# A change to a kernel

A Trainium2 kernel in raw Bass. Each change is traced through the code before it is run; then its result is given, and at the end why.

## The inputs

From the reference program:

~~~python
kernel_name = 'mk_gnn_preln_d4_gnn_r16_d17c29'
~~~

The reference program's inputs, by name, type and shape:

~~~text
x: float32 [6250, 256]
src: int32 [106250]
dst: int32 [106250]
edge_type_8: int32 [106250]
L0_gnn_Wq: float32 [256, 256]
L0_gnn_bq: float32 [256]
L0_gnn_Wk: float32 [256, 256]
L0_gnn_bk: float32 [256]
L0_gnn_Wv: float32 [256, 256]
L0_gnn_bv: float32 [256]
L1_gnn_W_in: float32 [256, 256]
L1_gnn_b_in: float32 [256]
L1_gnn_W_out: float32 [256, 256]
L1_gnn_b_out: float32 [256]
L1_gnn_W_ih: float32 [768, 512]
L1_gnn_b_ih: float32 [768]
L1_gnn_W_hh: float32 [768, 256]
L1_gnn_b_hh: float32 [768]
L2_gnn_weight: float32 [8, 256, 256]
L2_gnn_sl_w: float32 [256, 256]
L2_gnn_sl_b: float32 [256]
L3_gnn_W: float32 [256, 256]
L3_gnn_att_src: float32 [8, 32]
L3_gnn_att_dst: float32 [8, 32]
L3_gnn_bias: float32 [256]
L3_gnn_gamma: float32 [256]
L3_gnn_beta: float32 [256]
~~~

## The kernel

This version passes the check below. Parts that the changes do not touch are left out, as marked.

~~~python
from contextlib import ExitStack
import numpy as np
import concourse.bass as bass
from concourse import mybir
F32, I32, U8, BF16 = mybir.dt.float32, mybir.dt.int32, mybir.dt.uint8, mybir.dt.bfloat16
ALU, ACT, AX = mybir.AluOpType, mybir.ActivationFunctionType, mybir.AxisListType
DVE = mybir.EngineType.DVE
PE = mybir.EngineType.PE
P = 128
N, D, HEADS, DH, RELS, EDGES = 6250, 256, 8, 32, 8, 106250
TILES = 50
NP = TILES * P
COLS = 16 * -(-EDGES // (16 * P))
SLOTS = 880
GROUP = 8
RING = 16
ITERS = SLOTS // RING
# ... lines 18 to 20 left out
BIG = 1e38
# ... lines 22 to 25 left out
assert P * COLS + (TILES - 1) * (P - 1) < (SLOTS + 1) * P and SLOTS % RING == 0
class Chain:
# ... lines 28 to 39 left out
    def step(self, ins):
        ins.then_inc(self.sem, 1)
        self.n += 1
        return self.n
    def wait(self, n=None):
        self.eng.wait_ge(self.sem, self.base + (self.n if n is None else n))
    def then(self, ins):
        self.step(ins)
        self.wait()
# ... lines 49 to 51 left out
def build(nc, ctx, a, out):
# ... lines 53 to 58 left out
    def tile_rows(table, t, width=None):
        return table[bass.ds(t * P, P), :] if width is None else table[bass.ds(t * P, P), 0:width]
# ... lines 61 to 71 left out
    rows = sb("rows", [P, RING, ROW])
    oh = sb("oh", [P, 2, GROUP, P])
# ... lines 74 to 86 left out
    last = sb("last", [P, SLOTS])
# ... lines 88 to 96 left out
    idx = sb("idx", [P, RING], I32)
    idx2 = sb("idx2", [P, RING], I32)
    rdeg = sb("rdeg", [P, TILES])
    small = sb("small", [P, 64])
    psum = ctx.enter_context(nc.psum_tensor("psum", [P, 8, 512], F32))
    stage = sem("stage")
    ring = [sem(f"ring{b}") for b in range(RING)]
# ... lines 104 to 110 left out
    def prev(i, p, n=2):
        return n * i + p + 1
# ... lines 113 to 118 left out
    KEYS, EROWS = 1024, P * COLS // 1024
# ... lines 120 to 128 left out
    MASKS = 4
    mask = [kh[0:EROWS, 8 * KEYS + k * KEYS // 2:8 * KEYS + (k + 1) * KEYS // 2].bitcast(BF16) for k in range(MASKS)]
    PROWS = P - EROWS
# ... lines 132 to 157 left out
    def const_sync(sp):
        for to, name in ((u_dst, "dst"), (u_src, "src"), (u_typ, "typ")):
            sp.dma_start(to, a[name].rearrange("p c -> (p c)").rearrange("(r k) -> r k", k=KEYS)).then_inc(loaded, 16)
# ... lines 161 to 163 left out
    def const_gpsimd(pool):
        g = nc.gpsimd
        for b in range(RING):
            pool.dma_start(oh[:, 0, b, 0:8] if b < GROUP else oh[:, 1, b - GROUP, 0:8],
# ... lines 168 to 191 left out
        for b in range(RING):
# ... lines 193 to 197 left out
    def merge(c, to, of, d, flip=False, hi=None):
        v = nc.vector
        lo, hi = blocks(of, d)[:, :, 0], blocks(of, d)[:, :, 1] if hi is None else hi
        to_lo, to_hi = blocks(to, d)[:, :, 0], blocks(to, d)[:, :, 1]
        c.step(v.tensor_tensor(to_lo, lo, hi[:, :, ::-1] if flip else hi, ALU.min))
        c.then(v.tensor_tensor(to_hi, hi, lo[:, :, ::-1] if flip else lo, ALU.max))
# ... lines 204 to 207 left out
    def const_vector(dve):
# ... lines 209 to 240 left out
        c.then(v.tensor_tensor(idle, iota_row[0:PROWS, :].unsqueeze(1).to_broadcast([PROWS, PBLK, P]),
                               pad_f.unsqueeze(2).to_broadcast([PROWS, PBLK, P]), ALU.is_ge))
        c.step(v.tensor_scalar(idle_i, idle, 63.0, None, ALU.mult))
        c.then(v.tensor_copy(pads, tile1_pad_i.unsqueeze(2).to_broadcast([PROWS, PBLK, P])))
# ... lines 245 to 254 left out
        for k in range(FIRST_K + 1, LAST_K + 1):
# ... lines 256 to 260 left out
            merge(c, keys[1 - at], ps_cols(0), 1 << m, hi=upper(0, 1 << m))
# ... lines 262 to 267 left out
            merge(c, keys[1 - at], ps_cols(1), KEYS // 2, hi=upper(1, KEYS // 2))
# ... lines 269 to 273 left out
    def const_scalar(act):
        for m in range(PHASES):
            for half, d in enumerate((1 << m, KEYS // 2)):
                act.wait_ge(cols_turned, 2 * m + half + 1)
                nc.scalar.copy(upper(half, d), blocks(ps_cols(half), d)[:, :, 1]).then_inc(upper_kept, 1)
    SORTED = (sum(range(1, FIRST_K + 1)) + sum(range(FIRST_K + 1, LAST_K + 1)) + PHASES) % 2
    def const_tensor(pe):
        t = nc.tensor
        pe.wait_ge(consts, 11)
        for n in range(TILES - 1):
            pe.wait_ge(mask_ready, n + 1)
            for b in range(PBLK):
                mm = t.matmul(psum[:, 4, n:n + 1], mask[n % MASKS][:, b * P:(b + 1) * P], one_b[0:EROWS],
                              start=b == 0, stop=b == PBLK - 1)
            mm.then_inc(mask_used, 1)
        pe.wait_ge(cnt_ready, 1)
        by_row = tcount.rearrange("p (r b) -> p r b", b=PBLK)
        for b in range(PBLK):
            mm = t.matmul(psum[0:PROWS, 5, b:b + 1], by_row[:, :, b], ones[:, 0:1], start=True, stop=True)
        mm.then_inc(pads_ps, 1)
        at = sum(range(1, FIRST_K + 1)) % 2
        for m in range(PHASES):
            for half, stages in enumerate((1, m + 1)):
                at = (at + stages) % 2
                pe.wait_ge(cols_ready, 2 * m + half + 1)
                for b in range(PBLK):
                    mm = t.transpose(ps_cols(half)[:, b * P:(b + 1) * P], keys[at][:, b * P:(b + 1) * P], ident[:, :])
                mm.then_inc(cols_turned, 1)
# ... lines 302 to 326 left out
    def reload_vector(dve):
# ... lines 328 to 348 left out
        c.then(v.tensor_copy(last[:, :].rearrange("p (g s) -> p g s", s=GROUP), by_slot(6)))
    def reload_tensor(pe):
        def turn_blocks(bank, of):
            for s in range(GROUP):
                mm = nc.tensor.transpose(psum[:, bank + s // 4, (s % 4) * P:(s % 4 + 1) * P], of(s), ident[:, :])
            return mm
# ... lines 355 to 379 left out
    def tile_loop(eng, lo, step, count=None):
        def both(i, final=False):
# ... lines 382 to 390 left out
    def stream(sp, lo, table, outputs, used):
        def load(i, p):
            sp.wait_ge(used, prev(i, p))
            sp.dma_start(xb[p], tile_rows(table, 2 * (i - lo) + p)).then_inc(x_in[p], 16)
        def step(i, p, more):
            if more:
                load(i + 1, p)
            outputs(i, p)
# ... lines 399 to 418 left out
    def turn(pe, i, p):
        pe.wait_ge(norm_ready, now(i, p))
        for k in range(2):
            mm = nc.tensor.transpose(psum[:, p, k * P:(k + 1) * P], nb[p][:, k * P:(k + 1) * P], ident[:, :])
        mm.then_inc(turn_ps, 1)
# ... lines 424 to 426 left out
    def project(to, p, w, width, at, size, bias=None):
        for k in range(2):
            mm = nc.tensor.matmul(to, ht[p][:, k * P:(k + 1) * P], w[:, k * width + at:k * width + at + size],
                                  start=k == 0, stop=bias is None and k == 1)
        if bias is not None:
            mm = nc.tensor.matmul(to, ones[0:1, :], bias, start=False, stop=True)
        return mm
    def load_weights(sp, *pairs):
        for to, of in pairs:
            sp.dma_start(to, of).then_inc(weights_sem, 16)
# ... lines 437 to 451 left out
    def l0_vector(dve):
# ... lines 453 to 459 left out
        def step(i, p, ni, np_):
            if ni is not None:
                prepare(ni, np_)
            dve.wait_ge(proj_ps, now(i, p))
            nc.vector.tensor_copy(kh3[:, bass.ds(2 * i + p, 1), 0:D].rearrange("p a f -> p (a f)"),
                                  psum[:, 4 + p, 0:D]).then_inc(dve_evac, 1)
        prepare(0, 0)
        tile_loop(dve, 0, step, 2 * 3)
    def l0_scalar(act):
# ... lines 469 to 471 left out
        def step(i, p, ni, np_):
            if ni is not None:
                prepare(ni, np_)
            act.wait_ge(qv_ps, now(i, p))
            act.wait_ge(out_a[p], 16 * (i + 1))
            nc.scalar.mul(qv[p][:, 0:D], psum[:, 2 + p, 0:D], scale_q)
            nc.scalar.copy(qv[p][:, D:], psum[:, 2 + p, D:2 * D]).then_inc(a_ready, 1)
        prepare(0, 0)
        tile_loop(act, 0, step)
    def l0_tensor(pe):
        def step(i, p, ni, np_):
            pe.wait_ge(ht_ready, now(i, p))
            pe.wait_ge(a_ready, prev(i, p))
            project(psum[:, 2 + p, :], p, wts, W0, 0, 2 * D, brow[:, 0:2 * D]).then_inc(qv_ps, 1)
            if ni is not None:
                turn(pe, ni, np_)
            pe.wait_ge(dve_evac, prev(i, p))
            project(psum[:, 4 + p, 0:D], p, wts, W0, 2 * D, D, brow[:, 2 * D:3 * D]).then_inc(proj_ps, 1)
# ... lines 490 to 497 left out
    oh_ready, agg_done, acc_done = sem("oh_ready"), sem("agg_done"), sem("acc_done")
    def fetch_indices(pool, j, s0, h, table_idx):
        pool.wait_ge(ring[h * GROUP + GROUP - 1], landed(j - 1))
        nc.gpsimd.tensor_copy(idx[:, h * GROUP:(h + 1) * GROUP],
                              table_idx[:, bass.ds(s0 + h * GROUP, GROUP)]).then_inc(idx_ready, 1)
        pool.wait_ge(idx_ready, 2 * j + h + 1)
    def gather(pool, j, b, table, width):
        pool.wait_ge(agg_done, prev(j, b, RING))
        waited(pool)
        nc.gpsimd.indirect_dma_start(rows[:, b, 0:width], None, table,
                                     bass.IndirectOffsetOnAxis(idx[:, b:b + 1], 0)).then_inc(ring[b], 16)
    def slot_tiles(engine, s0, count=RING):
        _, tiles = nc.values_load_multi_w_load_instructions(
            tile_i[0:1, bass.ds(s0, count)], engines=[engine], min_val=0, max_val=TILES - 1,
# ... lines 512 to 518 stand in the diff
            ALU.is_equal).then_inc(oh_ready, 1)
    def aggregate(pe, j, b, at, width, banks=(6, 7)):
        pe.wait_ge(acc_done, now(j, b - len(banks), RING))
        nc.tensor.matmul(psum[:, banks[b % len(banks)], 0:width], oh[:, b // GROUP, b % GROUP],
                         rows[:, b, at:at + width], start=True, stop=True).then_inc(agg_done, 1)
    def accumulate(dve, j, b, tile, width, banks=(6, 7)):
        dve.wait_ge(agg_done, now(j, b, RING))
        dve.wait_ge(acc_done, now(j, b - 1, RING))
        to = acc3[:, bass.ds(tile, 1), 0:width].rearrange("p a f -> p (a f)")
        nc.vector.tensor_tensor(to, to, psum[:, banks[b % len(banks)], 0:width], ALU.add).then_inc(acc_done, 1)
    oht_ps, oht_sb, oht16_sb, wide_ready = sem("oht_ps"), sem("oht_sb"), sem("oht16_sb"), sem("wide_ready")
    key_ps, pair_used = sem("key_ps"), sem("pair_used")
    score_ready, score_ps, seg_ready = sem("score_ready"), sem("score_ps"), sem("seg_ready")
    scan_ready, back_ps, best_ready = sem("scan_ready"), sem("back_ps"), sem("best_ready")
    best_ps, max_ready, max_ps = sem("best_ps"), sem("max_ready"), sem("max_ps")
# ... lines 534 to 536 left out
    def att_place(*shape, part=P, count=2):
        size = int(np.prod(shape))
        at = att_at[0]
        att_at[0] += count * size
        assert att_at[0] <= wts.shape[1]
        return [wts[0:part, at + k * size:at + (k + 1) * size] for k in range(count)]
    att_at = [0]
    GH = GROUP * HEADS
    score = att_place(GH)
    shift = att_place(GH)
    BESTW, TOPW = GROUP * (HEADS + 1), 9 * HEADS
    best3 = att_place(3 * BESTW)
    best = [b[:, 0:BESTW] for b in best3]
    seg = att_place(P, part=GH)
    run = att_place(P, part=GH)
    pen = att_place(GROUP)
    mark = att_place(9 * HEADS + 1)
    found, ahead = att_place(9 * HEADS), att_place(9 * HEADS)
    both3 = att_place(3 * 2 * TOPW)
    top, halves = [b[:, 0:TOPW] for b in both3], [b[:, TOPW:2 * TOPW] for b in both3]
    pair2 = att_place(2 * HEADS)
    edge_half, edge_sum = att_place(2 * GH), att_place(2 * GH)
    mold = att_place(HEADS)
    alpha = att_place(HEADS)
    def hs(ap):
        return ap.rearrange("p (h s) -> p h s", s=GROUP)
    def sh(ap):
        return ap.rearrange("p (s h) -> p s h", h=HEADS)
    def one_hot_place():
        at = att_at[0]
        att_at[0] += GROUP * P
        assert att_at[0] <= wts.shape[1]
        return wts[:, at:at + GROUP * P].bitcast(BF16).rearrange("p (h g e) -> p h g e", h=2, g=GROUP)
    oh16, oht16 = one_hot_place(), one_hot_place()
# ... lines 571 to 580 stand in the diff
            step = c.then if k == 0 else (lambda ins: ins)
            last_one = step(v.tensor_tensor(rest, x, upper_half(x), ALU.subtract))
        return last_one
    def h9(ap):
        return ap.rearrange("p (h s) -> p h s", s=GROUP + 1)
    ps_turn = psum[:, 0, :].bitcast(BF16)
# ... lines 587 to 595 stand in the diff
        hi = lo + ITERS - 1
        banks = (1, 5, 6, 7)
        def steps(step, j, final=False):
            step(j, 0, j, 1)
            step(j, 1, None if final else j + 1, 0)
        def slot(j, h):
            return (j - lo) * RING + h * GROUP
        def on_gpsimd(pool):
            for j in range(lo, lo + ITERS):
                for h in range(2):
                    fetch_indices(pool, j, (j - lo) * RING, h, src_i)
                    for b in range(h * GROUP, (h + 1) * GROUP):
                        gather(pool, j, b, table, width)
        def turn_hot(pe, j, h):
            i = j - shift_j
            pe.wait_ge(oh_ready, 2 * j + h + 1)
            pe.wait_ge(oht16_sb, now(i, h - 1))
            for b in range(GROUP):
                mm = nc.tensor.transpose(ps_turn[:, b * P:(b + 1) * P], oh16[:, h, b], ident16)
            mm.then_inc(oht_ps, 1)
        def keys_of(pe, j, h, q, tiles):
            i = j - shift_j
            pe.wait_ge(oht_sb, now(i, h))
            pe.wait_ge(pair_used, now(i, 4 * h + q - 2, 8))
            for b in range(2):
                tile = kh3[:, bass.ds(tiles[2 * q + b], 1), 0:D].rearrange("p a f -> p (a f)")
                mm = nc.tensor.matmul(ps_pair(q)[:, b * D:(b + 1) * D], oht[:, h, 2 * q + b], tile,
                                      start=True, stop=True)
            mm.then_inc(key_ps, 1)
        def turn_scores(pe, j, h):
            pe.wait_ge(score_ready, now(j - shift_j, h))
            waited(pe, "pe")
            nc.tensor.transpose(ps_score, score[h], ident[:, :]).then_inc(score_ps, 1)
        def turn_back(pe, j, h):
            pe.wait_ge(scan_ready, now(j - shift_j, h))
            waited(pe, "pe")
            nc.tensor.transpose(ps_back, run[h], ident[0:GH, 0:GH]).then_inc(back_ps, 1)
# ... lines 633 to 641 stand in the diff
            if not dot:
# ... lines 643 to 655 stand in the diff
            for s in slots:
                if s % 2 == 0:
                    pe.wait_ge(msg_ready, now(j - shift_j, 4 * h + s // 2, 8))
                aggregate(pe, j, h * GROUP + s, vat, ACCW, banks)
        def tensor_step(pe, j, h, jn, hn):
# ... lines 661 to 673 stand in the diff
            if more and not dot:
                turn_scores(pe, jn, hn)
            sums_of(pe, j, h, range(2, 4))
            if more and dot:
                keys_of(pe, jn, hn, 3, tiles)
            if more and not dot:
                turn_back(pe, jn, hn)
            sums_of(pe, j, h, range(4, 8))
            if more and dot:
                turn_scores(pe, jn, hn)
                turn_back(pe, jn, hn)
        def on_tensor(pe):
            turn_hot(pe, lo, 0)
            if dot:
# ... lines 688 to 692 left out
            for j in range(lo, hi):
                steps(lambda *a: tensor_step(pe, *a), j)
            steps(lambda *a: tensor_step(pe, *a), hi, True)
        def keep_turned(act, j, h):
            i = j - shift_j
            act.wait_ge(oht_ps, now(i, h))
            act.wait_ge(max_ps, prev(i, h))
            if dot:
                act.wait_ge(key_ps, prev(i, 4 * h + 3, 8))
                nc.scalar.copy(oht[:, h].rearrange("p g e -> p (g e)"), ps_turn).then_inc(oht_sb, 1)
            nc.scalar.copy(oht16[:, h].rearrange("p g e -> p (g e)"), ps_turn).then_inc(oht16_sb, 1)
        def widen(act, j, h):
            act.wait_ge(oh_ready, 2 * j + h + 1)
            act.wait_ge(agg_done, prev(j, h * GROUP + GROUP - 1, RING))
            nc.scalar.copy(oh[:, h].rearrange("p g e -> p (g e)"),
                           oh16[:, h].rearrange("p g e -> p (g e)")).then_inc(wide_ready, 1)
        def marks_of(act, j, h):
# ... lines 710 to 716 stand in the diff
                          -BIG).then_inc(mark_ready, 1)
        def fetch_halves(act, j, h):
            act.wait_ge(shifted, prev(j - shift_j, h))
            tiles = slot_tiles(mybir.EngineType.Activation, slot(j, h), GROUP)
            for s in range(GROUP):
                ins = nc.scalar.copy(
                    both3[h].rearrange("p (k b h s) -> p k b h s", k=3, b=2, s=GROUP + 1)[:, :, 1, :, s + 1],
                    adst_parts[:, :, bass.ds(tiles[s], 1), :].rearrange("p k a f -> p k (a f)"))
            ins.then_inc(halves_set, 1)
        def scalar_step(act, j, h, jn, hn):
            i = j - shift_j
            if not dot:
                tiles = slot_tiles(mybir.EngineType.Activation, slot(j, h), GROUP)
            if jn is not None:
                keep_turned(act, jn, hn)
# ... lines 732 to 734 left out
            nc.scalar.activation(rows[:, h * GROUP:(h + 1) * GROUP, vat + D:vat + ACCW], sh(shift[h]),
                                 ACT.Exp).then_inc(weight_ready, 1)
            if jn is not None:
                widen(act, jn, hn)
                marks_of(act, jn, hn)
                if not dot:
                    fetch_halves(act, jn, hn)
            if not dot:
                for s in range(GROUP):
                    act.wait_ge(kept, (j - lo) * RING + h * GROUP + s + 1)
                    nc.scalar.copy(m3[:, bass.ds(tiles[s], 1), :].rearrange("p a f -> p (a f)"),
                                   h9(top[h])[:, :, s + 1]).then_inc(kept, 1)
        def on_scalar(act):
            if not dot:
# ... lines 749 to 752 left out
            if not dot:
                fetch_halves(act, lo, 0)
            for j in range(lo, hi):
                steps(lambda *a: scalar_step(act, *a), j)
            steps(lambda *a: scalar_step(act, *a), hi, True)
        def group_rows(h):
            return rows[:, h * GROUP:(h + 1) * GROUP, :]
        def multiply_keys(dve, j, h, q):
            for b in range(2):
                dve.wait_ge(ring[h * GROUP + 2 * q + b], landed(j))
            dve.wait_ge(key_ps, now(j - shift_j, 4 * h + q, 8))
# ... lines 764 to 766 left out
        def sum_scores(dve, j, h):
            dve.wait_ge(pair_used, now(j - shift_j, 4 * h + 3, 8))
            nc.vector.tensor_reduce(score[h].rearrange("p (h s) -> p s h", s=GROUP),
                                    group_rows(h)[:, :, 0:D].rearrange("p s (h d) -> p s h d", h=HEADS),
                                    axis=AX.X, op=ALU.add).then_inc(score_ready, 1)
        def source_scores(dve, c, j, h):
            for b in range(GROUP):
                dve.wait_ge(ring[h * GROUP + b], landed(j))
            nc.vector.tensor_copy(score[h].rearrange("p (h s) -> p s h", s=GROUP),
                                  group_rows(h)[:, :, D:ACCW]).then_inc(score_ready, 1)
        def scan_scores(dve, c, j, h):
            i = j - shift_j
# ... lines 779 to 785 stand in the diff
            c.then(nc.vector.tensor_tensor(hs(best[h][:, 0:GH]), hs(ps_back),
                                           lastg.unsqueeze(1).to_broadcast([P, HEADS, GROUP]), ALU.mult))
            parts = [best3[h][:, k * BESTW:(k + 1) * BESTW] for k in range(3)]
            split(c, nc.vector, parts, GH).then_inc(best_ready, 1)
# ... lines 790 to 798 stand in the diff
            c.then(v.tensor_tensor_scan(ahead[h], mark[h][:, 0:9 * HEADS], found[h], -BIG, ALU.add, ALU.max))
            c.then(v.tensor_tensor_scan(top[h][:, ::-1], mark[h][:, 1:9 * HEADS + 1][:, ::-1], ahead[h][:, ::-1],
                                        -BIG, ALU.add, ALU.max))
            split(c, v, [both3[h][:, 2 * k * TOPW:(2 * k + 1) * TOPW] for k in range(3)], TOPW).then_inc(max_ready, 1)
            old, new = h9(found[h])[:, :, 0], h9(top[h])[:, :, 0]
            if not dot:
                dve.wait_ge(halves_set, 2 * (j - lo) + h + 1)
                half = h9(halves[h])[:, :, 1]
                c.step(v.tensor_tensor(pair2[h][:, 0:HEADS], old, half, ALU.add))
                c.then(v.tensor_tensor(pair2[h][:, HEADS:], new, half, ALU.add))
                c.then(v.scalar_tensor_tensor(pair2[h], pair2[h], 0.2, pair2[h], ALU.mult, ALU.max))
                old, new = pair2[h][:, 0:HEADS], pair2[h][:, HEADS:]
            v.tensor_tensor(mold[h], old, new, ALU.subtract).then_inc(fall_ready, 1)
        def shift_scores(dve, c, j, h):
# ... lines 813 to 822 stand in the diff
                                   ALU.add))
            c.then(v.tensor_tensor(sums[:, 1], part[:, :, 0], part[:, :, 1], ALU.add))
            c.then(v.scalar_tensor_tensor(edge_sum[h], edge_sum[h], 0.2, edge_sum[h], ALU.mult, ALU.max))
            v.tensor_tensor(shift[h], edge_sum[h][:, 0:GH], edge_sum[h][:, GH:], ALU.subtract).then_inc(shifted, 1)
        def lower_sums(dve, c, j, h, tile):
            v = nc.vector
            dve.wait_ge(alpha_ready, now(j - shift_j, h))
            acc0 = acc3[:, bass.ds(tile, 1), :].rearrange("p a f -> p (a f)")
            dve.wait_ge(acc_done, now(j, h * GROUP - 1, RING))
            c.step(v.tensor_tensor(acc0[:, 0:D].rearrange("p (h d) -> p h d", h=HEADS),
                                   acc0[:, 0:D].rearrange("p (h d) -> p h d", h=HEADS),
                                   alpha[h].unsqueeze(2).to_broadcast([P, HEADS, DH]), ALU.mult))
            c.step(v.tensor_tensor(acc0[:, D:ACCW], acc0[:, D:ACCW], alpha[h], ALU.mult))
        def weigh_values(dve, j, h, q):
            if q == 0:
                dve.wait_ge(weight_ready, now(j - shift_j, h))
            val = group_rows(h)[:, 2 * q:2 * q + 2, vat:vat + D].rearrange("p s (h d) -> p s h d", h=HEADS)
            wgt = group_rows(h)[:, 2 * q:2 * q + 2, vat + D:vat + ACCW]
            nc.vector.tensor_tensor(val, val, wgt.unsqueeze(3).to_broadcast([P, 2, HEADS, DH]),
                                    ALU.mult).then_inc(msg_ready, 1)
        def vector_step(dve, c, j, h, jn, hn, first=False):
            more = jn is not None
            back = 0 if first else 4
            tiles = slot_tiles(DVE, slot(j, h) - back, GROUP + back)
            def add_before(slots):
                for s in slots:
                    b = h * GROUP - 4 + s
# ... lines 850 to 858 stand in the diff
            shift_scores(dve, c, j, h)
            lower_sums(dve, c, j, h, tiles[back])
            weigh_values(dve, j, h, 0)
            if more and not dot:
                source_scores(dve, c, jn, hn)
            for q in range(1, 4):
                weigh_values(dve, j, h, q)
            c.wait()
            if dot:
                for s in range(4):
                    if more:
                        multiply_keys(dve, jn, hn, s)
# ... lines 871 to 876 stand in the diff
                add(1)
                if more:
# ... lines 879 to 884 stand in the diff
        def on_vector(dve):
            v, c = nc.vector, v_own.bind(dve)
            if dot:
                dve.wait_ge(sums_clear, 1)
            else:
                c.step(v.memset(acc[:, :], 0.0))
            for h in range(2):
                c.step(v.memset(h9(mark[h][:, 0:9 * HEADS])[:, :, 0], -BIG))
                c.step(v.memset(mark[h][:, 9 * HEADS:], -BIG))
                c.step(v.memset(best3[h][:, BESTW:], 0.0))
# ... lines 895 to 900 stand in the diff
                sum_scores(dve, lo, 0)
            else:
                source_scores(dve, c, lo, 0)
            scan_scores(dve, c, lo, 0)
            vector_step(dve, c, lo, 0, lo, 1, first=True)
            vector_step(dve, c, lo, 1, lo + 1, 0)
            for j in range(lo + 1, hi):
                steps(lambda *a: vector_step(dve, c, *a), j)
            steps(lambda *a: vector_step(dve, c, *a), hi, True)
            dve.wait_ge(acc_done, now(hi, RING - 1, RING))
# ... lines 911 to 914 left out
    def l0e_sync(sp):
        def outputs(i, p):
# ... lines 917 to 920 left out
            sp.dma_start(tile_rows(h1_tab, t),
                         kh3[:, bass.ds(t, 1), 0:D].rearrange("p a f -> p (a f)")).then_inc(out_b[p], 16)
# ... lines 923 to 926 left out
    def l0e_vector(dve):
        v, c = nc.vector, v_own.bind(dve)
        def prepare(i, p):
            total = acc3[:, bass.ds(2 * (i - TI) + p, 1), :].rearrange("p a f -> p (a f)")
# ... lines 931 to 933 left out
            c.then(v.tensor_tensor(x1b[p].rearrange("p (h d) -> p h d", h=HEADS),
                                   total[:, 0:D].rearrange("p (h d) -> p h d", h=HEADS),
                                   zinv[p].unsqueeze(2).to_broadcast([P, HEADS, DH]), ALU.mult))
# ... lines 937 to 940 left out
        def step(i, p, ni, np_):
            if ni is not None:
                prepare(ni, np_)
            normalise(dve, c, i, p, x1b)
            dve.wait_ge(norm_ready, now(i, p))
            v.tensor_scalar_max(kh3[:, bass.ds(2 * (i - TI) + p, 1), 0:D].rearrange("p a f -> p (a f)"), nb[p],
                                0.0).then_inc(b_ready, 1)
# ... lines 948 to 950 left out
    def l0e_scalar(act):
        root(act, TI, 0)
        tile_loop(act, TI, lambda i, p, ni, np_: ni is not None and root(act, ni, np_))
# ... lines 954 to 964 left out
    USES = RING // TABLES
    same = oht
    K1 = ITERS
    def l1_gpsimd(pool):
        pool.wait_ge(ones_set, 1)
        with pool.Fori(K1, K1 + ITERS) as j:
            i = j - K1
            for h in range(2):
                fetch_indices(pool, j, i * RING, h, src_i)
                for b in range(h * GROUP, (h + 1) * GROUP):
                    gather(pool, j, b, h1_tab, D)
                for b in range(h * GROUP, (h + 1) * GROUP):
                    k, n = b % TABLES, b // TABLES
                    pool.wait_ge(out_sb, now(i, b, RING))
# ... lines 979 to 981 left out
                    nc.gpsimd.indirect_dma_start(
                        src_sum[k], bass.IndirectOffsetOnAxis(idx2[:, b:b + 1], 0),
# ... lines 984 to 986 left out
    def l1_vector(dve):
# ... lines 988 to 992 left out
        with dve.Fori(K1, K1 + ITERS) as j:
            i = j - K1
            c.enter(i, 2 * (GROUP + 2))
            s0 = i * RING
            tiles = slot_tiles(DVE, s0)
            for h in range(2):
                one_hots(dve, j, s0, h)
                for q in range(2):
                    dve.wait_ge(out_ps, prev(i, h * GROUP + 4 * q + 3, RING))
                v.tensor_copy(srcb[h], src_f[:, bass.ds(s0 + h * GROUP, GROUP)]).then_inc(srcb_ready, 1)
                dve.wait_ge(srcb_ready, now(i, h))
                for q in range(2):
                    dve.wait_ge(row_ps, now(i, 2 * h + q, 4))
                    v.tensor_tensor(same[:, h, 4 * q:4 * q + 4], psum[:, q, :].rearrange("p (g e) -> p g e", g=4),
                                    srcb[h][:, 4 * q:4 * q + 4].unsqueeze(2).to_broadcast([P, 4, P]),
# ... lines 1008 to 1022 left out
        dve.wait_ge(acc_done, now(K1 + ITERS - 1, RING - 1, RING))
    def l1_scalar(act):
        act.wait_ge(ones_set, 1)
        with act.Fori(K1, K1 + ITERS) as j:
            i = j - K1
            for h in range(2):
                for q in range(2):
                    act.wait_ge(merged_ps, now(i, 2 * h + q, 4))
                    nc.scalar.copy(merged[:, h, 4 * q:4 * q + 4].rearrange("p g e -> p (g e)"),
                                   psum[:, 2 + q, :]).then_inc(merged_sb, 1)
                for b in range(h * GROUP, (h + 1) * GROUP):
                    act.wait_ge(out_ps, now(i, b, RING))
                    act.wait_ge(table_done[b % TABLES], ZEROED + 16 * ((i - 1) * USES + b // TABLES + 1))
                    nc.scalar.copy(rows[:, b, OUT_AT:OUT_AT + KHW], psum[:, 4 + b % 2, 0:KHW]).then_inc(out_sb, 1)
    def l1_tensor(pe):
        t = nc.tensor
        pe.wait_ge(ones_set, 1)
        with pe.Fori(K1, K1 + ITERS) as j:
            i = j - K1
            tiles = slot_tiles(PE, i * RING)
            for h in range(2):
                pe.wait_ge(srcb_ready, now(i, h))
                for q in range(2):
                    pe.wait_ge(same_ready, now(i, 2 * h + q - 2, 4))
                    for b in range(4):
                        mm = t.matmul(psum[:, q, b * P:(b + 1) * P],
                                      srcb[h][:, 4 * q + b:4 * q + b + 1].to_broadcast([P, P]), ident[:, :],
                                      start=True, stop=True)
                    mm.then_inc(row_ps, 1)
                pe.wait_ge(oh_ready, 2 * j + h + 1)
                for q in range(2):
                    pe.wait_ge(same_ready, now(i, 2 * h + q, 4))
                    pe.wait_ge(merged_sb, now(i, 2 * h + q - 2, 4))
                    for b in range(4):
                        mm = t.matmul(psum[:, 2 + q, b * P:(b + 1) * P], oh[:, h, 4 * q + b],
                                      same[:, h, 4 * q + b], start=True, stop=True)
                    mm.then_inc(merged_ps, 1)
                for b in range(GROUP):
# ... lines 1061 to 1063 left out
                    pe.wait_ge(out_sb, now(i, n - 2, RING))
                    tile = kh3[:, bass.ds(tiles[n], 1), :].rearrange("p a f -> p (a f)")
# ... lines 1066 to 1076 left out
    oh_flat, place[0] = oh[:, :, :, :].rearrange("p h g e -> p (h g e)"), 0
# ... lines 1078 to 1088 left out
    def gru_sync(sp):
# ... lines 1090 to 1094 left out
        def load_sums(i, p):
            sp.wait_ge(pre_ready, prev(i, p))
# ... lines 1097 to 1116 left out
    def gru_vector(dve):
        v, c = nc.vector, v_own.bind(dve)
        def prepare(i, p):
            t = 2 * i + p
            total = acc3[:, bass.ds(t, 1), :].rearrange("p a f -> p (a f)")
# ... lines 1122 to 1131 left out
            c.step(v.tensor_copy(rdeg[:, bass.ds(t, 1)], cinv[p][:, 0:1]))
            v.tensor_scalar(gin[p], total[:, 0:D], cinv[p][:, 0:1], None, ALU.mult)
            v.tensor_scalar(gout[p], part[0][:, 0:D], cinv[p][:, 1:2], None, ALU.mult)
            v.tensor_copy(gh[p], kh3[:, bass.ds(t, 1), 0:D].rearrange("p a f -> p (a f)")).then_inc(pre_ready, 1)
        def step(i, p, ni, np_):
            if ni is not None:
                prepare(ni, np_)
            dve.wait_ge(pre_ready, now(i, p))
            dve.wait_ge(gx_in[p], 16 * (i + 1))
            c.step(v.tensor_tensor(gx[p], gx[p], gh[p], ALU.add))
            dve.wait_ge(gate_sb, now(i, p))
            dve.wait_ge(cand_ps, now(i, p))
            c.then(v.tensor_tensor(gate[p][:, 0:D], gate[p][:, 0:D], psum[:, 5 + 2 * p, D:2 * D], ALU.mult))
            v.tensor_tensor(gate[p][:, 0:D], gate[p][:, 0:D], psum[:, 5 + 2 * p, 0:D], ALU.add).then_inc(new_ready, 1)
            dve.wait_ge(cand_ready, now(i, p))
            c.then(v.tensor_tensor(cand[p], cand[p], gh[p], ALU.subtract))
            c.then(v.tensor_tensor(cand[p], cand[p], gate[p][:, D:2 * D], ALU.mult))
            c.then(v.tensor_tensor(gx[p], gx[p], cand[p], ALU.add))
            dve.sem_inc(x2_ready, 1)
# ... lines 1151 to 1155 left out
    def gru_scalar(act):
        s = nc.scalar
        def turned(i, p):
            act.wait_ge(gt_ps, now(i, p))
            s.copy(gt[p], psum[:, 0, :])
            s.copy(ght[p], psum[:, 1, 0:D])
            s.copy(gind[p], psum[0:1, 1, D:2 * D]).then_inc(gt_sb, 1)
        def convolved(i, p):
            act.wait_ge(conv_ps, now(i, p))
            s.copy(gct[p], psum[:, 2 + p, :]).then_inc(conv_sb, 1)
        def step(i, p, ni, np_):
            act.wait_ge(gate_ps, now(i, p))
            s.activation(gate[p], psum[:, 4 + 2 * p, :], ACT.Sigmoid).then_inc(gate_sb, 1)
            if ni is not None:
                turned(ni, np_)
                convolved(ni, np_)
            act.wait_ge(new_ready, now(i, p))
            s.activation(cand[p], gate[p][:, 0:D], ACT.Tanh).then_inc(cand_ready, 1)
# ... lines 1174 to 1176 left out
    def gru_tensor(pe):
        t = nc.tensor
        def turn_all(i, p):
# ... lines 1180 to 1186 left out
            for w in range(2):
                mm = t.matmul(psum[0:1, 1, D + w * P:D + (w + 1) * P], cone[p][:, w:w + 1], ident[:, :],
                              start=True, stop=True)
            mm.then_inc(gt_ps, 1)
        def convolve(i, p):
            pe.wait_ge(gt_sb, now(i, p))
            pe.wait_ge(conv_sb, prev(i, p))
            for w, (wc, bc) in enumerate(((w_in, b_in), (w_out, b_out))):
                for o in range(2):
                    to = psum[:, 2 + p, (2 * w + o) * P:(2 * w + o + 1) * P]
                    for k in range(2):
                        t.matmul(to, wc[:, k * D + o * P:k * D + (o + 1) * P],
                                 gt[p][:, (2 * w + k) * P:(2 * w + k + 1) * P], start=k == 0, stop=False)
                    mm = t.matmul(to, bc[:, o * P:(o + 1) * P], gind[p][:, w * P:(w + 1) * P],
                                  start=False, stop=True)
            mm.then_inc(conv_ps, 1)
        def gates(i, p):
            bank = psum[:, 4 + 2 * p, :]
            pe.wait_ge(conv_sb, now(i, p))
            pe.wait_ge(gate_sb, prev(i, p))
# ... lines 1207 to 1213 left out
        def candidate_in(i, p):
            bank = psum[:, 5 + 2 * p, :]
            pe.wait_ge(new_ready, prev(i, p))
# ... lines 1217 to 1227 left out
        def step(i, p, ni, np_):
            gates(i, p)
            if ni is not None:
                turn_all(ni, np_)
            candidate_in(i, p)
            if ni is not None:
                convolve(ni, np_)
            candidate_hidden(i, p)
# ... lines 1236 to 1250 left out
    def rel_sync(sp):
        load_weights(sp, (wts[:, 0:2 * W2].rearrange("p (k n) -> p k n", k=2), kmajor(a["w2"], 2)),
                     (brow[:, 0:D], a["b2"]))
        def outputs(i, p):
# ... lines 1255 to 1258 left out
            sp.dma_start(hw_tab[bass.ds((2 * li + p) * P * RELS, P * RELS), :].rearrange("(n r) f -> n (r f)", r=RELS),
# ... lines 1260 to 1266 left out
    def rel_vector(dve):
# ... lines 1268 to 1274 left out
        def step(i, p, ni, np_):
            li = i - 2 * TI
            if ni is not None:
                prepare(ni, np_)
            dve.wait_ge(chunk_ps, now(li, 5 * p + 3, 10))
            dve.wait_ge(out_a[p], 16 * (i + 1))
            v.tensor_copy(hwb[p][:, 1536:2048], psum[:, 5, :]).then_inc(chunk_dve, 1)
            dve.wait_ge(chunk_dve, now(li, 2 * p, 4))
            dve.sem_inc(a_ready, 1)
            dve.wait_ge(chunk_ps, now(li, 5 * p + 4, 10))
            v.tensor_tensor(xsb[p], psum[:, 6, 0:D], xsb[p], ALU.add).then_inc(chunk_dve, 1)
            dve.wait_ge(chunk_dve, now(li, 2 * p + 1, 4))
            dve.sem_inc(b_ready, 1)
        prepare(2 * TI, 0)
        tile_loop(dve, 2 * TI, step, 2 * 4)
    def rel_scalar(act):
# ... lines 1291 to 1293 left out
        def step(i, p, ni, np_):
            li = i - 2 * TI
            act.wait_ge(out_a[p], 16 * (i + 1))
            for k, (at, size) in enumerate(CHUNKS[:ON_ACT]):
                act.wait_ge(chunk_ps, now(li, 5 * p + k, 10))
                nc.scalar.copy(hwb[p][:, at:at + size], psum[:, 2 + k, :]).then_inc(chunk_act, 1)
                if k == 1 and ni is not None:
                    prepare(ni, np_)
        prepare(2 * TI, 0)
        tile_loop(act, 2 * TI, step)
    def rel_tensor(pe):
        def step(i, p, ni, np_):
            li = i - 2 * TI
            pe.wait_ge(ht_ready, now(i - TI, p))
            for k, (at, size) in enumerate(CHUNKS):
                if k == 3 and ni is not None:
                    turn(pe, ni, np_)
                if k < ON_ACT:
                    pe.wait_ge(chunk_act, now(li, 3 * (p - 1) + k, 6))
                else:
                    pe.wait_ge(chunk_dve, now(li, 2 * (p - 1) + k - ON_ACT, 4))
                project(psum[:, 2 + k, 0:size], p, wts, W2, at, size,
                        brow[:, 0:D] if k == 4 else None).then_inc(chunk_ps, 1)
# ... lines 1317 to 1321 left out
    def l2_gpsimd(pool):
        with pool.Fori(K2, K2 + ITERS) as j:
            for h in range(2):
                fetch_indices(pool, j, (j - K2) * RING, h, rel_i)
                for b in range(h * GROUP, (h + 1) * GROUP):
                    gather(pool, j, b, hw_tab, D)
    def l2_vector(dve):
        dve.wait_ge(sums_clear, 2)
        with dve.Fori(K2, K2 + ITERS) as j:
            s0 = (j - K2) * RING
            tiles = slot_tiles(DVE, s0)
            for h in range(2):
                one_hots(dve, j, s0, h)
                for b in range(h * GROUP, (h + 1) * GROUP):
                    accumulate(dve, j, b, tiles[b], D)
        dve.wait_ge(acc_done, now(K2 + ITERS - 1, RING - 1, RING))
# ... lines 1338 to 1363 left out
    def l3_vector(dve):
        v, c = nc.vector, v_own.bind(dve)
        def prepare(i, p):
# ... lines 1367 to 1369 left out
            v.scalar_tensor_tensor(x3b[p], acc3[:, bass.ds(t, 1), 0:D].rearrange("p a f -> p (a f)"),
                                   rdeg[:, bass.ds(t, 1)], xb[p], ALU.mult, ALU.add).then_inc(x_used, 1)
# ... lines 1372 to 1376 left out
        def step(i, p, ni, np_):
            t = 2 * (i - 3 * TI) + p
            if ni is not None:
                prepare(ni, np_)
            dve.wait_ge(act_evac, now(i - 3 * TI, p))
            c.step(v.tensor_tensor(prod[p][:, 0:D], xr[p][:, 0:D], att_src, ALU.mult))
            n = c.step(v.tensor_tensor(prod[p][:, D:], xr[p][:, 0:D], att_dst, ALU.mult))
            c.wait(n - 1)
            c.step(v.tensor_reduce(xr[p][:, D:ACCW], prod[p][:, 0:D].rearrange("p (h d) -> p h d", h=HEADS),
                                   axis=AX.X, op=ALU.add))
            tgt = adst3[:, bass.ds(t, 1), :].rearrange("p a f -> p (a f)")
            c.wait(n)
            c.then(v.tensor_reduce(tgt, prod[p][:, D:].rearrange("p (h d) -> p h d", h=HEADS),
                                   axis=AX.X, op=ALU.add))
            c.then(v.tensor_tensor(aself[p], xr[p][:, D:ACCW], tgt, ALU.add))
            c.then(v.scalar_tensor_tensor(own3[:, bass.ds(t, 1), :].rearrange("p a f -> p (a f)"),
                                          aself[p], 0.2, aself[p], ALU.mult, ALU.max))
            dve.sem_inc(b_ready, 1)
        dve.wait_ge(att_in, 16)
        c.then(v.memset(mnode[:, :], -BIG))
# ... lines 1397 to 1400 left out
    def l3_scalar(act):
# ... lines 1402 to 1404 left out
        def step(i, p, ni, np_):
            act.wait_ge(proj_ps, now(i - 2 * TI, p))
            act.wait_ge(out_a[p], 16 * (i + 1))
            nc.scalar.copy(xr[p][:, 0:D], psum[:, 2 + p, 0:D]).then_inc(act_evac, 1)
            if ni is not None:
                prepare(ni, np_)
        prepare(3 * TI, 0)
        tile_loop(act, 3 * TI, step)
    def l3_tensor(pe):
        def step(i, p, ni, np_):
            pe.wait_ge(ht_ready, now(i - TI, p))
            pe.wait_ge(act_evac, prev(i - 3 * TI, p))
            project(psum[:, 2 + p, 0:D], p, wts, D, 0, D).then_inc(proj_ps, 1)
            if ni is not None:
                turn(pe, ni, np_)
# ... lines 1420 to 1439 left out
    def final_vector(dve):
# ... lines 1441 to 1454 left out
        def total_of(t, n):
            return acc3[0:n, bass.ds(t, 1), 0:D].rearrange("p a f -> p (a f)")
        def finish(tiles, i):
            for t, n, p in tiles:
                def factor(f):
                    return t8(f)[0:n, bass.ds(t, 1), :].rearrange("p a f -> p (a f)").unsqueeze(2) \
# ... lines 1461 to 1518 left out
    def final_tensor(pe):
        def rows_of(t, n, start=False, stop=False):
            pe.wait_ge(row_ready, t + 1)
            row = acc3[0:n, bass.ds(t, 1), 0:D].rearrange("p a f -> p (a f)")
            return nc.tensor.matmul(psum[:, 0, 0:D], ones[0:n, :], row, start=start, stop=stop)
        def squares_of(t, n, p, start=False, stop=False):
            pe.wait_ge(sq_ready, t + 1)
            mm = nc.tensor.matmul(psum[:, 1, 0:D], ones[0:n, :], sq[p][0:n], start=start, stop=stop)
            return mm.then_inc(var_ps if stop else sq_used, 1)
        pe.sem_inc(sq_used, 2)
        rows_of(0, P, start=True)
# ... lines 1530 to 1534 left out
        squares_of(0, P, 0, start=True)
# ... lines 1536 to 1576 left out
    def start_vector(dve):
# ... lines 1578 to 1581 left out
        give(dve, RING, acc_done)
# ... lines 1583 to 1652 left out
~~~

## The check

Each version is built for the chip and then run in the instruction-level simulator with its race detector on. The run must end, and the outputs must be finite and agree with the reference within bounds. A version can fail by a data race, a semaphore race, a deadlock, NaN or inf, wrong values, a read of memory that it has not written, or a refusal by the build. The simulator fills memory that was never written with NaN and refuses most reads of bytes that still belong to an earlier tile. The race detector takes semaphore waits and drains, with what follows from them, as order. Queue order serves between TensorE's matmuls and transposes, except in the row-tile case below; on another engine it does not order a compute instruction's write after an earlier compute instruction's read, whatever the distance. It also counts as data races, when nothing orders them, two engines on one PSUM bank and 32-partition quadrant, reads included; two matmuls from different row tiles of one tiling mode into one bank and quadrant; and two Pool instructions in which different Q7 cores both read or both write the same 16 partitions, the cores being counted from each operand's start partition. A wait on an engine's compute instruction covers its earlier compute instructions. Most reads of SBUF or PSUM bytes last written under another tensor's name are refused, padding included.

## Change 1, to the kernel above

~~~diff
--- before.py
+++ after.py
@@ -512,7 +512,8 @@
             skip_runtime_bounds_check_because="a minimum with TILES - 1 made them")
         return tiles
     def one_hots(dve, j, s0, h, to=oh):
-        dve.wait_ge(agg_done, prev(j, h * GROUP + GROUP - 1, RING))
+        if to is oh:
+            dve.wait_ge(agg_done, prev(j, h * GROUP + GROUP - 1, RING))
         nc.vector.tensor_tensor(
             to[:, h], iota_row[:, :].unsqueeze(1).to_broadcast([P, GROUP, P]),
             dl[:, bass.ds(s0 + h * GROUP, GROUP)].unsqueeze(2).to_broadcast([P, GROUP, P]),
@@ -571,10 +572,10 @@
     ident16 = att_place(P // 2, count=1)[0].bitcast(BF16)
     def upper_half(ap):
         return ap.bitcast(BF16).rearrange("p (n t) -> p n t", t=2)[:, :, 1]
-    def best_part(h, k):
-        return upper_half(best3[h][:, k * BESTW:(k + 1) * BESTW]).rearrange("p (c s) -> p c s", s=GROUP)
-    def both_part(h, k):
-        return upper_half(both3[h][:, 2 * k * TOPW:2 * (k + 1) * TOPW]).rearrange("p (k h s) -> p k h s", k=2, s=GROUP + 1)
+    def best_parts(h):
+        return upper_half(best3[h]).rearrange("p (k c s) -> p k c s", k=3, s=GROUP)
+    def both_parts(h):
+        return upper_half(both3[h]).rearrange("p (k b h s) -> p k b h s", k=3, b=2, s=GROUP + 1)
     def split(c, v, parts, width):
         for k in range(2):
             x, rest = parts[k][:, 0:width], parts[k + 1][:, 0:width]
@@ -587,9 +588,11 @@
     ps_pair = lambda q: psum[:, 2 + q % 2, :]
     ps_score = psum[0:GH, 4, 0:P]
     ps_back = psum[:, 4, P:P + GH]
-    ps_best = psum[:, 4, 256:256 + GROUP * 9].rearrange("p (s c) -> p s c", c=9)
-    ps_max = psum[:, 4, 384:384 + GH]
-    ps_both = psum[:, 4, 384:384 + 2 * GH].rearrange("p (s k h) -> p s k h", k=2, h=HEADS)
+    ps_best = psum[:, 4, 192:192 + 3 * BESTW].rearrange("p (s k c) -> p s k c", k=3, c=9)
+    ps_max = psum[:, 4, 0:3 * GH].rearrange("p (s k h) -> p s k h", k=3, h=HEADS)
+    ps_both = psum[:, 2, 0:6 * GH].rearrange("p (s k b h) -> p s k b h", k=3, b=2, h=HEADS)
+    placed = att_place(BESTW)
+    peak = att_place(GH)
     def attention(k, ka, dot, table, width, vat):
         lo = k * ITERS
         shift_j = lo - ka * ITERS
@@ -633,9 +636,7 @@
         def best_of(pe, j, h):
             pe.wait_ge(best_ready, now(j - shift_j, h))
             for s in range(GROUP):
-                for k in range(3):
-                    mm = nc.tensor.matmul(ps_best[:, s, :], oh16[:, h, s], best_part(h, k)[:, :, s],
-                                          start=k == 0, stop=k == 2)
+                mm = nc.tensor.matmul(ps_best[:, s], oh16[:, h, s], best_parts(h)[:, :, :, s], start=True, stop=True)
             mm.then_inc(best_ps, 1)
         def maxima_of(pe, j, h):
             pe.wait_ge(oht16_sb, now(j - shift_j, h))
@@ -643,13 +644,12 @@
                 pe.wait_ge(halves_set, 2 * (j - lo) + h + 1)
             pe.wait_ge(max_ready, now(j - shift_j, h))
             for s in range(GROUP):
-                for k in range(3):
-                    if dot:
-                        mm = nc.tensor.matmul(sh(ps_max)[:, s, :], oht16[:, h, s], both_part(h, k)[:, 0, :, s + 1],
-                                              start=k == 0, stop=k == 2)
-                    else:
-                        mm = nc.tensor.matmul(ps_both[:, s], oht16[:, h, s], both_part(h, k)[:, :, :, s + 1],
-                                              start=k == 0, stop=k == 2)
+                if dot:
+                    mm = nc.tensor.matmul(ps_max[:, s], oht16[:, h, s], both_parts(h)[:, :, 0, :, s + 1],
+                                          start=True, stop=True)
+                else:
+                    mm = nc.tensor.matmul(ps_both[:, s], oht16[:, h, s], both_parts(h)[:, :, :, :, s + 1],
+                                          start=True, stop=True)
             mm.then_inc(max_ps, 1)
         def sums_of(pe, j, h, slots):
             pe.wait_ge(wide_ready, 2 * (j - shift_j) + h + 1)
@@ -661,13 +661,13 @@
             more = jn is not None
             if more and dot:
                 tiles = slot_tiles(PE, slot(jn, hn), GROUP)
-            best_of(pe, j, h)
             if more:
                 turn_hot(pe, jn, hn)
-            maxima_of(pe, j, h)
+            best_of(pe, j, h)
             if more and dot:
                 keys_of(pe, jn, hn, 0, tiles)
                 keys_of(pe, jn, hn, 1, tiles)
+            maxima_of(pe, j, h)
             sums_of(pe, j, h, range(0, 2))
             if more and dot:
                 keys_of(pe, jn, hn, 2, tiles)
@@ -710,7 +710,9 @@
             i = j - shift_j
             act.wait_ge(scan_ready, prev(i, h))
             nc.scalar.mul(seg[h], starts[:, bass.ds(2 * (j - lo) + h, 1), :].rearrange("p a e -> p (a e)"),
-                          -BIG).then_inc(seg_ready, 1)
+                          -BIG)
+            act.wait_ge(best_ps, prev(i, h))
+            nc.scalar.copy(best[h][:, GH:], last[:, bass.ds(slot(j, h), GROUP)]).then_inc(seg_ready, 1)
             act.wait_ge(max_ready, prev(i, h))
             nc.scalar.mul(h9(mark[h][:, 0:9 * HEADS])[:, :, 1:9],
                           new_tile[:, bass.ds(slot(j, h), GROUP)].unsqueeze(1).to_broadcast([P, HEADS, GROUP]),
@@ -779,7 +781,6 @@
             dve.wait_ge(score_ps, now(i, h))
             dve.wait_ge(seg_ready, now(i, h))
             nc.vector.tensor_tensor_scan(run[h], seg[h], ps_score, -BIG, ALU.add, ALU.max).then_inc(scan_ready, 1)
-            c.step(nc.vector.tensor_copy(best[h][:, GH:], last[:, bass.ds(slot(j, h), GROUP)]))
         def take_best(dve, c, j, h):
             dve.wait_ge(back_ps, now(j - shift_j, h))
             lastg = last[:, bass.ds(slot(j, h), GROUP)]
@@ -790,9 +791,11 @@
         def update_maxima(dve, c, j, h):
             v, i = nc.vector, j - shift_j
             dve.wait_ge(best_ps, now(i, h))
-            c.then(v.tensor_scalar(pen[h].unsqueeze(2), ps_best[:, :, HEADS:HEADS + 1], -1.0, BIG,
+            at_node = placed[h].rearrange("p (s c) -> p s c", c=9)
+            c.then(v.tensor_reduce(at_node, ps_best.rearrange("p s k c -> p s c k"), axis=AX.X, op=ALU.add))
+            c.then(v.tensor_scalar(pen[h].unsqueeze(2), at_node[:, :, HEADS:HEADS + 1], -1.0, BIG,
                                    ALU.add, ALU.mult))
-            c.step(v.tensor_tensor(h9(found[h])[:, :, 1:9].rearrange("p h s -> p s h"), ps_best[:, :, 0:HEADS],
+            c.step(v.tensor_tensor(h9(found[h])[:, :, 1:9].rearrange("p h s -> p s h"), at_node[:, :, 0:HEADS],
                                    pen[h].unsqueeze(2).to_broadcast([P, GROUP, HEADS]), ALU.add))
             c.then(v.tensor_copy(h9(found[h])[:, :, 0], h9(top[1 - h])[:, :, 8]))
             dve.wait_ge(mark_ready, now(i, h))
@@ -813,10 +816,12 @@
             v, i = nc.vector, j - shift_j
             dve.wait_ge(max_ps, now(i, h))
             if dot:
-                v.tensor_tensor(sh(shift[h]), score[h].rearrange("p (h s) -> p s h", s=GROUP), sh(ps_max),
+                c.then(v.tensor_reduce(sh(peak[h]), ps_max.rearrange("p s k h -> p s h k"), axis=AX.X, op=ALU.add))
+                v.tensor_tensor(sh(shift[h]), score[h].rearrange("p (h s) -> p s h", s=GROUP), sh(peak[h]),
                                 ALU.subtract).then_inc(shifted, 1)
                 return
-            c.then(v.tensor_copy(edge_half[h], ps_both.rearrange("p s k h -> p (s k h)")))
+            c.then(v.tensor_reduce(edge_half[h].rearrange("p (s b h) -> p s b h", b=2, h=HEADS),
+                                   ps_both.rearrange("p s k b h -> p s b h k"), axis=AX.X, op=ALU.add))
             part = edge_half[h].rearrange("p (s k h) -> p s k h", k=2, h=HEADS)
             sums = edge_sum[h].rearrange("p (k s h) -> p k s h", k=2, h=HEADS)
             c.step(v.tensor_tensor(sums[:, 0], score[h].rearrange("p (h s) -> p s h", s=GROUP), part[:, :, 1],
@@ -850,9 +855,11 @@
                     accumulate(dve, j if b >= 0 else j - 1, b % RING, tiles[s], ACCW, banks)
             def add(s):
                 accumulate(dve, j, h * GROUP + s, tiles[back + s], ACCW, banks)
+            def hots_after_next():
+                if jn is not None and (jn, hn) != (hi, 1):
+                    dve.wait_ge(wide_ready, 2 * (j - shift_j) + h + 1)
+                    one_hots(dve, jn + hn, slot(jn + hn, 0), h, oh16)
             take_best(dve, c, j, h)
-            if more:
-                one_hots(dve, jn, slot(jn, 0), hn, oh16)
             add_before(range(0, back // 2))
             update_maxima(dve, c, j, h)
             add_before(range(back // 2, back))
@@ -871,6 +878,7 @@
                     add(s)
                 if more:
                     sum_scores(dve, jn, hn)
+                    hots_after_next()
                     scan_scores(dve, c, jn, hn)
             else:
                 add(0)
@@ -879,6 +887,7 @@
                     scan_scores(dve, c, jn, hn)
                 add(2)
                 add(3)
+                hots_after_next()
             if not more:
                 for s in range(4, 8):
                     accumulate(dve, j, h * GROUP + s, tiles[back + s], ACCW, banks)
@@ -895,6 +904,7 @@
             c.step(v.memset(top[1], -BIG))
             c.then(v.tensor_copy(ident16, ident[:, :]))
             one_hots(dve, lo, 0, 0, oh16)
+            one_hots(dve, lo, 0, 1, oh16)
             if dot:
                 for q in range(4):
                     multiply_keys(dve, lo, 0, q)
~~~

### Trace

1. The diff, hunk by hunk.
 - `one_hots`: the wait on `agg_done` is kept only for `to is oh`.
 - `best_parts`, `both_parts`: one view over all three split parts.
 - PSUM map: `ps_best` bank 4 columns 192:408, `ps_max` bank 4 0:192, `ps_both` bank 2 0:384. New `placed` (2×72) and `peak` (2×64) in `wts`.
 - `best_of`, `maxima_of`: one matmul per slot, start and stop both true.
 - `tensor_step`: `turn_hot` before `best_of`; `maxima_of` after keys 0 and 1.
 - `marks_of`: ScalarE now copies `last` to `best[h][:, GH:]`, after `best_ps`, before `seg_ready`.
 - `scan_scores`: the DVE copy is removed.
 - `update_maxima`, `shift_scores`: `tensor_reduce` over the three parts.
 - `vector_step`: `hots_after_next` builds `oh16` two groups ahead, after `wide_ready`; `on_vector` primes both halves.

2. Widths. GH = 64, BESTW = 8·9 = 72, TOPW = 72. `best3[h]` has 216 words, and "p (k c s)" gives 3·9·8 = 216. `both3[h]` has 432 = 3·2·8·9. `ps_best` holds 8·27 = 216 columns, ending at 408; `ps_both` 8·48 = 384; `ps_max` 8·24 = 192. All lie within 512-column banks. Each matmul writes 27, 24 or 48 contiguous columns of one bank.

3. Are all operand bytes written? Column 8 of parts 1 and 2 of `best3` is not produced by `split(c, nc.vector, parts, GH)`, which covers 64 columns. The line `v.memset(best3[h][:, BESTW:], 0.0)` fills it with zero, so the summed count is the part 0 count. For `both3`, b = 0 is written by the second scan in `update_maxima` (`top[h]`) for k = 0 and by `split(..., TOPW)` for k = 1 and 2, and b = 1, columns s+1, by `fetch_halves` for all k; `maxima_of` reads only s+1 and waits on `halves_set`. Closed.

4. Values. The old chain added parts 0, 1, 2 in PSUM. Now each lands separately and fp32 `tensor_reduce` adds them; the Trainium skill says that add folds from the first element, so the order is the same. Each matmul has start true, so no stale `has_written` bit matters even though each clears the bits of the bank: no group stays open. Closed.

5. Reduce operands. `ps_best` as "p s c k" is [P,8,9,3] to [P,8,9]. `ps_both` as "p s b h k" is [P,8,2,8,3], four free dimensions with steps 48, 8, 1, 16; b and h merge to 16 at step 1. The SBUF page describes an operand as a 4-D element layout beside a channel count, so four free dimensions fit even unmerged. One PSUM input, fp32 SBUF output: legal for VectorE.

6. Does `ps_max` (0:192) destroy `ps_score` (0:128) or `ps_back` (128:192)? In group n, DVE reads `ps_score` in the scan and `ps_back` in `take_best`, both before `max_ready`. PE writes `ps_max` after `max_ready`. Then `turn_scores` of n+1 overwrites 0:128; it waits `score_ready`, incremented in the dot case by `sum_scores`, which stands after `shift_scores` on DVE, where `ps_max` is read and followed by a wait. Closed. The same waits keep PE and DVE apart on bank 4: `best_of` waits `best_ready` after the `ps_back` read, and `maxima_of` waits `max_ready` after `at_node` is reduced.

7. Bank 2 serves `ps_pair` for dot and `ps_both` otherwise. In the second kind, aggregates use banks 1, 5, 6, 7 and `ps_turn` bank 0. `maxima_of` n+1 waits `max_ready` n+1, issued after `shift_scores` n waited on its reduce through `c.then`. Entering from l3, ScalarE read bank 2 there; DVE waited `act_evac` for each tile, and PE's first write follows DVE's `max_ready`. Closed.

8. Indices of `hots_after_next`. Step (lo,0): next (lo,1), so `jn + hn` = lo+1 and half 0. Step (lo,1): next (lo+1,0), so lo+1 and half 1. Step (hi,0): next (hi,1), skipped. Step (hi,1): `jn` None, skipped. With the two primes that makes 110 one-hots for 55 iterations, and `oh_ready` rises in the order 2j+h+1 that its waits assume. `j` comes from Python ranges, so the tuple comparison is between integers.

9. Does the early overwrite of `oh16[:, h]` race with readers of (j,h)? Readers are `turn_hot`, `best_of` and `widen`. The wait `wide_ready, 2 * (j - shift_j) + h + 1` covers `widen`, counted as in `sums_of`. `update_maxima` of the same step waited `best_ps` now(i,h), covering `best_of` and the earlier `turn_hot`. Aggregates read `oh`, whose rewrite by `widen` still waits `agg_done`. Closed without the removed wait.

10. Did the removed `agg_done` wait order `rows` too? `multiply_keys` and `source_scores` wait `ring` at landed(j), and each gather waited `agg_done` prev. Exp on ScalarE follows `shifted`, which follows those. Closed.

11. Can the new orders deadlock? PE step n: `turn_hot` n+1 needs `oh_ready` n+1, issued by DVE in step n−1, after a wait on `widen` n−1 that ScalarE made in step n−2. Then `best_of` n needs `best_ready`. Keys 0 and 1 of n+1 need `oht_sb` n+1, made by `keep_turned` at the start of scalar step n from `oht_ps`, `max_ps` n−1 and `key_ps` n−1; and `pair_used` of group n q = 2, 3, both given in DVE step n−1. None needs `max_ps` n, so `maxima_of` n is reached. DVE's `add_before` needs aggregates 4..7 of n−1, issued in PE step n−1. No cycle.

12. The ScalarE copy. Its `best_ps` wait is prev(i,h) = 2i+h+1. From `acc_done`, given RING and waited with `now`, `now` is n(i+1)+p+1; `best_ps` was already waited with `now`, so it must start at 2, and prev means the use two groups earlier. For (lo,0) of the first attention that is 1 against 2: passes. `marks_of` n+1 thus needs `best_ps` n−1, long met. PE reads the copied columns after `best_ready` from DVE, which had waited `seg_ready`. The unincremented `mul` of `seg` is covered, since a wait on the copy covers earlier ScalarE instructions. `last` comes from the reload phase; the phase boundary is left out.

13. `placed[h]`: written with `c.then`, read by `pen` and by `found`, the latter covered by the next `c.then`. `peak[h]`: written with `c.then`, read by the subtraction; the later `c.wait()` on `lower_sums` steps covers that read before the write two groups on. Dropping the `c.step` copy shifts no fixed number: `c.n` counts itself.

14. Space: `wts` growth is 144 + 128 = 272 words of an existing tensor, guarded by `assert att_at[0] <= wts.shape[1]`. The listed places sum to about 5202 words before, 5474 after; the declaration of `wts` is left out, so this cannot be decided here.

15. The new prime `one_hots(dve, lo, 0, 1, oh16)` overwrites weight bytes that PE read in an earlier phase (rel's, before the second attention). DVE waited `proj_ps` (l0) or `act_evac` (l3) of the last tile, which follow PE's projections. Closed.

16. Forecast: no fault found. The riskiest new access is `oh16` rewritten two groups ahead, closed by `dve.wait_ge(wide_ready, ...)` together with the `best_ps` wait; next is `ps_max` over `ps_score`, closed by `max_ready` and, for the next group's `turn_scores`, by `score_ready`. The remaining risk is the unseen width of `wts`. A pass is expected.

Verdict before the run: it passes the check (chance of passing: 85 in 100).

### Result

The version passed the check. It also gave the right result on a Trainium2 chip.

## Why change 1 passed

A near version failed with a data race:

~~~text
PsumBankConflict: PSUM bank conflict (core 0): DVE READ(psum) and the earlier PE WRITE(psum) both use PSUM bank 5, partitions 0-31, and nothing orders them: the earlier instruction is PE instruction #12585 and engine DVE is only synchronized with PE instructions through #12584.
Prior Instruction I-89308 :  PE Matmult out=[dt.float32@psum_set+2944:[[4096, 64], [1, 128]]] in=[dt.float32@ident_set:[[128, 128], [1, 128]], dt.float32@wts_set+64:[[5632, 128], [1, 64]]] start_tensor_calc=True stop_tensor_calc=True is_transpose=True tile_size=(128, 64) tile_position=(0, 0)  update:S[score_ps]++1
[cut]
~~~

From that version to this one:

~~~diff
--- before.py
+++ after.py
@@ -587,8 +587,8 @@
     ps_turn = psum[:, 0, :].bitcast(BF16)
     ps_pair = lambda q: psum[:, 2 + q % 2, :]
-    ps_score = psum[0:GH, 5, 384:384 + P]
-    ps_back = psum[:, 6, 384:384 + GH]
-    ps_best = psum[:, 4, 0:3 * BESTW].rearrange("p (s k c) -> p s k c", k=3, c=9)
-    ps_max = psum[:, 4, 256:256 + 3 * GH].rearrange("p (s k h) -> p s k h", k=3, h=HEADS)
+    ps_score = psum[0:GH, 4, 0:P]
+    ps_back = psum[:, 4, P:P + GH]
+    ps_best = psum[:, 4, 192:192 + 3 * BESTW].rearrange("p (s k c) -> p s k c", k=3, c=9)
+    ps_max = psum[:, 4, 0:3 * GH].rearrange("p (s k h) -> p s k h", k=3, h=HEADS)
     ps_both = psum[:, 2, 0:6 * GH].rearrange("p (s k b h) -> p s k b h", k=3, b=2, h=HEADS)
     placed = att_place(BESTW)
~~~

Four PE results now share bank 4: `ps_score`, `ps_back`, `ps_best`, `ps_max`. Disjoint columns do not help. The Trainium skill's PSUM page and the checker both key conflicts on bank and 32-partition quadrant.

What keeps it right is that PE and DVE take turns there. DVE reads `ps_score` and increments `scan_ready`, for which `turn_back` waits. It reads `ps_back` before `best_ready`, for which `best_of` waits. It reduces `ps_best` with `c.then` before `max_ready`, for which `maxima_of` waits. It reduces `ps_max` with `c.then` in `shift_scores`, before the next `score_ready`, for which `turn_scores` waits.

The near version put `ps_score` at `psum[0:GH, 5, 384:384 + P]`; the message's offset 2944 is 5·512 + 384. Bank 5 is also in `banks = (1, 5, 6, 7)`, so `accumulate` reads slots 1 and 5 there. `turn_scores` waits for `score_ready`, not for `acc_done`, so nothing orders its transpose, PE #12585, with such a read. DVE was synchronized only through #12584. The pair is likely `turn_scores` for `score[1]` (`wts_set+64`) against an `accumulate`. In the second attention kind `turn_scores` directly follows `sums_of(pe, j, h, range(0, 2))`, which fits #12584 being slot 1's aggregate. `ps_back` in bank 6 had the same exposure by reading (not run separately).

The trace in hindsight. Step 6 decided it: it followed the bank 4 handoffs through `score_ready`, `best_ready` and `max_ready`, the region the near version's fault concerns. It could have added that bank 4 is outside the aggregates' `banks`. Step 14's sums recount correctly: 5202 words before, 5474 after. It left the width of `wts` open; the near version's operand shows a row step of 5632, so 5474 fits with 158 words spare, and the build passed. Step 12 inferred the starting value of `best_ps`, whose own line is left out, from the printed waits, step 7 left the other phases' boundaries to unseen lines in part, and step 12 did so for `last`; the pass settles these for the checker, and the separate chip run gave the right result.

To carry over. When small matmul or transpose outputs are moved between PSUM banks, list every engine that reads or writes the new bank in any columns, and check that semaphore waits or drains, with what follows from them, order each PE write there against every such access by another engine in the same 32-partition quadrant.
